# A change to a kernel

A Trainium2 kernel in raw Bass. Each change is traced through the code before it is run; then its result is given, and at the end why.

## The inputs

From the reference program:

~~~python
kernel_name = 'mk_decoder_preln_d1_seqx_r8_ef5d93'
~~~

The reference program's inputs, by name, type and shape:

~~~text
x: float32 [4, 512, 128]
ctx_1024: float32 [4, 77, 128]
L0_attn_Wq: float32 [128, 128]
L0_attn_bq: float32 [128]
L0_attn_Wk: float32 [128, 128]
L0_attn_bk: float32 [128]
L0_attn_Wv: float32 [128, 128]
L0_attn_bv: float32 [128]
L0_attn_Wo: float32 [128, 128]
L0_attn_bo: float32 [128]
L0_attn_rel_key: float32 [256, 8]
L0_xattn_Wq: float32 [128, 128]
L0_xattn_Wk: float32 [128, 128]
L0_xattn_Wv: float32 [128, 128]
L0_xattn_Wp: float32 [128, 128]
L0_xattn_bp: float32 [128]
L0_xattn_ln_g: float32 [8]
L0_xattn_ln_b: float32 [8]
L0_ffn_gate_w: float32 [8, 128]
L0_ffn_lb_bias: float32 [8]
L0_ffn_w1: float32 [8, 128, 128]
L0_ffn_w2: float32 [8, 128, 128]
L0_ffn_cfc: float32 [128, 128]
L0_ffn_cproj: float32 [128, 128]
~~~

## The kernel

This version passes the check below. Parts that the changes do not touch are left out, as marked.

~~~python
from contextlib import ExitStack
import numpy as np
import concourse.bass as bass
from concourse import mybir
F32 = mybir.dt.float32
ALU = mybir.AluOpType
ACT = mybir.ActivationFunctionType
AX_X = mybir.AxisListType.X
B, S, D = 4, 512, 128
H, HD = 16, 8
HQ = 4
M = 77
E = 8
P = 256
T = 128
TB = S // T
QT = 4
QG = 16
HH = H // 2
HALF_ROWS = HH * HD
STEPS = S // QG
BS = T // QG
SCALE = HD ** -0.5
EPS = 1e-5
RW = P + 3 * QG
# ... lines 26 to 39 stand in the diff
    for name, width in pack:
        out[name] = (at, at + width)
        at += width
    return out, at
def build(nc, x, ctx_in, pack_a, pack_b, rel_base, out):
# ... lines 45 to 51 stand in the diff
        def sem(name):
            return stack.enter_context(nc.semaphore(name))
        pa_sb = sb("pack_a_sb", [128, wide_a])
        pb_sb = sb("pack_b_sb", [128, wide_b])
        ca = {n: pa_sb[:, a:z] for n, (a, z) in cols_a.items()}
        cb = {n: pb_sb[:, a:z] for n, (a, z) in cols_b.items()}
        ident = ca["ident"]
        X = sb("X", [128, B * TB, D])
# ... lines 60 to 62 left out
        xnT = sb("xnT", [128, S])
        stat = sb("stat", [128, 6, TB * H])
# ... lines 65 to 67 left out
        V_now = sb("V_now", [128, TB, H, HQ * HD])
# ... lines 69 to 71 left out
        q_blk = sb("q_blk", [128, 2, T, HH])
        q_rel = sb("q_rel", [128, 2, T, HH])
        prob = sb("prob", [128, 4, 2, S])
        pt_even = sb("pt_even", [128, 3, H, T])
        pt_odd = sb("pt_odd", [128, 1, H, T])
        pt_diag = sb("pt_diag", [128, 2, H, T])
# ... lines 78 to 84 stand in the diff
        spread2 = sb("spread2", [128, 2, T])
        spread = spread2[:, 0, :]
# ... lines 87 to 109 stand in the diff
        relu = prob_flat[:, 0:1024].rearrange("p (a b) -> p a b", a=2)
        hidden = prob_flat[:, 1024:2048].rearrange("p (a b) -> p a b", a=2)
        rt = scratch[:, 5120:6144]
# ... lines 113 to 116 left out
        psS = stack.enter_context(nc.psum_tensor("psS", [128, 4, 512], F32))
        psT = stack.enter_context(nc.psum_tensor("psT", [128, 2, 512], F32))
        psO = stack.enter_context(nc.psum_tensor("psO", [128, 512], F32))
        psM = stack.enter_context(nc.psum_tensor("psM", [128, 512], F32))
# ... lines 121 to 128 left out
        ln_var = sem("ln_var")
        seed_log = sem("seed_log")
        seeded = sem("seeded")
        ln_done = sem("ln_done")
        bias_added = sem("bias_added")
        transposed = sem("transposed")
        psT_read = [sem("psT_read0"), sem("psT_read1")]
        psT_ready = [sem("psT_ready0"), sem("psT_ready1")]
        q_ready, k_ready = sem("q_ready"), sem("k_ready")
        qT_ready = sem("qT_ready")
        v_ready = sem("v_ready")
        q_blk_ready, q_rel_ready = sem("q_blk_ready"), sem("q_rel_ready")
        scores_ready, max_ready = sem("scores_ready"), sem("max_ready")
        scores_read = sem("scores_read")
        psO_ready, psO_read = sem("psO_ready"), sem("psO_read")
# ... lines 144 to 156 stand in the diff
        ONE = 1
        PRO = 1 + B
        UNITS = 48
        BLOCKS = B * TB
# ... lines 161 to 164 left out
        def width(blk, u):
# ... lines 166 to 182 left out
        def copies_of(g, u, i):
            blk = ORDER[g % TB]
            js = units(blk)[i]
            bank = psT[:, (first_unit[g, u] + i) % 2, :]
            out = []
            whole = [j for j in js if j < blk]
# ... lines 189 to 192 left out
            if js[-1] == blk:
                w, at = width(0, u), 256 * len(whole)
                out.append((pt_diag[0:w, g % 2, :, QG * u:QG * (u + 1)].rearrange("p (r h) i -> p r h i", r=2),
                            bank[0:w, at:at + 256].rearrange("p (r i h) -> p r h i", h=HH, r=2)))
# ... lines 197 to 217 stand in the diff
            sp.dma_start(X[:], x.rearrange("b (t p) d -> p (b t) d", p=T)).then_inc(x_loaded, 16)
            sp.dma_start(pa_sb[:], pack_a).then_inc(a_loaded, 16)
            sp.dma_start(rel[:], rel_base).then_inc(rel_base_loaded, 16)
            sp.dma_start(ctx_sb, ctx_in.rearrange("b m d -> m b d")).then_inc(ctx_loaded, 16)
            sp.dma_start(pb_sb[:], pack_b).then_inc(b_loaded, 16)
            sp.wait_ge(rel0_ready, 1)
            sp.wait_ge(rel_base_loaded, 16)
# ... lines 225 to 232 left out
            def load_queries(b, turns, slots_used):
                q_now = q_dram[bass.ds(b, 1)]
                for n, blk in turns:
                    if slots_used:
                        sp.wait_ge(q_rel_ready, b * TB + n - 1)
                    for half in range(2):
                        for i in range(QT):
                            at = HALF_ROWS * half + HD * i
                            sp.dma_start(q_rep[at:at + HD, n % 2, :, :],
                                         q_now[:, HALF_ROWS * half:HALF_ROWS * (half + 1), (blk + 1) * T:(blk + 2) * T]
                                         .rearrange("o (h d) i -> d (o h) i", d=HD)).then_inc(q_rep_loaded[n % 2], 16)
            store_queries(0)
            sp.wait_ge(q_stored, 16)
            sp.wait_ge(const_ready, 1)
            load_queries(0, blocks()[:2], False)
# ... lines 248 to 263 stand in the diff
                sp.wait_ge(e_added, (b + 1) * (E + 1) + ONE)
                sp.dma_start(out[bass.ds(b, 1)].rearrange("o (t p) d -> p (o t) d", p=T),
                             X[:, bass.ds(b * TB, TB), :]).then_inc(out_stored, 16)
            sp.wait_ge(out_stored, 16 * B)
        @block.gpsimd
        def _(pool):
            pool.sem_inc(h_sq, ONE)
            nc.gpsimd.memset(q_rep[:], 1.0).then_inc(const_ready, 1)
            nc.gpsimd.memset(V_now[:], 0.0).then_inc(const_ready, 1)
# ... lines 273 to 306 left out
            pool.wait_ge(qT_ready, 1 + ONE)
            build_queries(0, True)
            with pool.Fori(1, B) as b:
                build_queries(b, False)
            def prepare(b):
                pool.wait_ge(ln_var, b + B + 1)
# ... lines 313 to 343 stand in the diff
                    pool.wait_ge(e_ready, b * (E + 1) + max(e - 1, 0) + ONE)
                    nc.gpsimd.tensor_tensor(hidden[:, e % 2], relu[:, e % 2], relu[:, e % 2],
                                            ALU.mult).then_inc(h_sq, 1)
# ... lines 347 to 350 left out
        def _(act):
            for started in (*psT_read, scores_read, h_relu):
                act.sem_inc(started, ONE)
            def seed(i, st, groups):
                nc.scalar.activation(st[:, 3, 0:groups], st[:, 2, 0:groups], ACT.Ln).then_inc(seed_log, 1)
                act.wait_ge(seed_log, i + 1)
                nc.scalar.activation(st[:, 5, 0:groups], st[:, 3, 0:groups], ACT.Exp, scale=-0.5).then_inc(seeded, 1)
# ... lines 358 to 363 left out
            def project(b, more):
# ... lines 365 to 374 left out
                nc.scalar.activation(kT[:, bass.ds(b * S, S)], psS[:, 1, :], ACT.Identity,
                                     bias=ca["bk"]).then_inc(scores_read, 1)
# ... lines 377 to 397 left out
            for s in range(ALL_STEPS):
# ... lines 399 to 401 left out
                if s >= 4:
                    k = final_unit(s - 4)
                    act.wait_ge(psT_ready[k % 2], PRO + k // 2 + 1)
# ... lines 405 to 410 left out
                    copy_units(s - 2)
                if g and u == 5:
                    copy_inverses(g - 1)
# ... lines 414 to 474 stand in the diff
            def copy_tokens(b):
                act.wait_ge(transposed, b + 1)
                nc.scalar.activation(xnT_next, psO[:], ACT.Copy).then_inc(xn_copied, 1)
            def move_tokens(b):
                act.wait_ge(xn_copied, b + 1)
                nc.scalar.activation(xnT[:], xnT_next, ACT.Copy).then_inc(xn_moved, 1)
                act.wait_ge(g_ready, b + 1)
                nc.scalar.activation(r_exp, psM[:, 0:TB * E], ACT.Exp, scale=-1.0).then_inc(g_exp, 1)
# ... lines 483 to 499 left out
        def _(dve):
            class Chain:
                def __init__(self):
                    self.base, self.n = 0, 0
                def loop(self, i, start, per):
                    self.base, self.n, self.per = start + i * per, 0, per
                def done(self):
                    assert self.n == self.per, self.n
                def link(self, ins):
                    self.n += 1
                    ins.then_inc(vec_step, 1)
                    dve.wait_ge(vec_step, self.base + self.n)
            c = Chain()
            LN, HN = 8, 8
# ... lines 514 to 521 left out
            def ln_centre(b):
                xt = X[:, bass.ds(b * TB, TB), :]
                c.link(v.reduce_sum(stat[:, 0, 0:TB], xt, AX_X))
                c.link(v.tensor_scalar(stat[:, 4, 0:TB], stat[:, 0, 0:TB], 1.0 / D, None, ALU.mult))
                c.link(v.tensor_tensor(xc[:], xt, stat[:, 4, 0:TB].unsqueeze(2).to_broadcast([128, TB, D]),
                                       ALU.subtract))
            def ln_variance():
                c.link(v.tensor_tensor(sq[:], xc[:], xc[:], ALU.mult))
                c.link(v.reduce_sum(stat[:, 1, 0:TB], sq[:], AX_X))
                v.tensor_scalar(stat[:, 2, 0:TB], stat[:, 1, 0:TB], 1.0 / D, EPS,
                                ALU.mult, ALU.add).then_inc(ln_var, 1)
            def ln_scale(seeds, stage_used=None):
                refine(stat, TB, seeds)
                if stage_used is not None:
                    dve.wait_ge(psT_ready[1], stage_used)
                v.tensor_tensor(stage[:], xc[:], stat[:, 3, 0:TB].unsqueeze(2).to_broadcast([128, TB, D]),
                                ALU.mult).then_inc(ln_done, 1)
# ... lines 539 to 542 left out
            def head_centre(src, xc_, sq_, st, parts, groups):
# ... lines 544 to 549 left out
                v.tensor_scalar(st[:, 2, 0:groups], st[:, 1, 0:groups], 1.0 / HD, EPS,
                                ALU.mult, ALU.add).then_inc(hn_var, 1)
            def head_scale(dst, xc_, st, parts, groups, seeds):
                refine(st, groups, seeds)
                v.tensor_tensor(heads(dst), heads(xc_),
                                st[:, 3, 0:groups].unsqueeze(2).to_broadcast([parts, groups, HD]),
# ... lines 556 to 562 stand in the diff
                            ALU.subtract).then_inc(rel0_ready, 1)
            dve.wait_ge(x_loaded, 16)
            def project(b):
                dve.wait_ge(q_ready, b + 1)
                v.tensor_scalar(qT[:, bass.ds(b * S, S)], psS[:, 0, :], ca["bq"], SCALE,
                                ALU.add, ALU.mult).then_inc(qT_ready, 1)
                dve.wait_ge(psO_ready, b + 1 + ONE)
                v.tensor_tensor(V[:, bass.ds(b * TB, TB), :, :].rearrange("p t h d -> p t (h d)"),
                                psO[:].rearrange("p (t f) -> p t f", t=TB),
                                ca["bv"].unsqueeze(1).to_broadcast([128, TB, D]), ALU.add).then_inc(psO_read, 1)
# ... lines 573 to 591 left out
            def add_y(k, tile):
                dve.wait_ge(y_ready, k + 1)
                xt = X[:, bass.ds(tile, 1), :].rearrange("p o d -> p (o d)")
                v.tensor_tensor(xt, psM[:, T:2 * T], xt, ALU.add).then_inc(y_added, 1)
# ... lines 596 to 619 left out
            for s in range(ALL_STEPS):
# ... lines 621 to 629 left out
                v.tensor_reduce(neg_max[:, s % 2], psS[:, 2 * (s % 2):2 * (s % 2) + 2, 0:wide],
                                AX_X, ALU.max, negate=True).then_inc(max_ready, 1)
# ... lines 632 to 635 left out
            copy_units(ALL_STEPS - 1)
            spread_sums(BLOCKS - 1)
            finish(BLOCKS - 1)
# ... lines 639 to 706 stand in the diff
                                       psM[:, 0:TB * E].rearrange("p (t e) -> p t e", t=TB),
                                       cb["lb"].unsqueeze(1).to_broadcast([128, TB, E]), ALU.add))
                mine = r_z.unsqueeze(2).to_broadcast([128, TB * E, E])
# ... lines 710 to 713 left out
                before = cb["before"].unsqueeze(1).to_broadcast([128, TB, E * E])
# ... lines 715 to 729 left out
            def experts(b, more):
                dve.wait_ge(we_ready, 2 * b + 2)
                for e in range(E + 1):
                    dve.wait_ge(e_ready, b * (E + 1) + e + 1 + ONE)
                    dve.wait_ge(e_added, b * (E + 1) + e + ONE)
                    if e == E:
                        xt = X[:, bass.ds(b * TB, TB), :]
# ... lines 737 to 739 left out
                    for t in range(TB):
                        xt = X[:, bass.ds(b * TB + t, 1), :].rearrange("p o d -> p (o d)")
                        ins = v.scalar_tensor_tensor(out=xt, in0=psT[:, e % 2, t * T:t * T + T],
# ... lines 743 to 762 left out
        def _(pe):
            mm = nc.tensor.matmul
# ... lines 765 to 804 left out
            def project_o(k, w):
                pe.wait_ge(psO_read, PRO + k + 1)
                mm(psM[:, T:2 * T], oT[:], w, start=True, stop=True).then_inc(y_ready, 1)
# ... lines 808 to 813 left out
            def scores(s):
# ... lines 815 to 822 left out
                for c in range(QG // QT):
                    q0 = QG * u + QT * c
                    for half in range(2):
                        rows = slice(HALF_ROWS * half, HALF_ROWS * (half + 1))
# ... lines 827 to 829 left out
                for c in range(QG // QT):
# ... lines 831 to 833 left out
                    for half in range(2):
                        rows = slice(HALF_ROWS * half, HALF_ROWS * half + QT * HD + QT)
# ... lines 836 to 854 left out
            def attend_block(g, i):
                blk = ORDER[g % TB]
                if i == 0:
                    if g % TB == 0:
                        pe.wait_ge(v_ready, g // TB + 1)
                    last = final_unit(g * BS + BS - 1)
# ... lines 861 to 890 left out
            project_o(BLOCKS - 1, cb["wo"])
            pe.wait_ge(y_added, B * TB + ONE)
            pe.wait_ge(hn_done, 1)
# ... lines 894 to 974 stand in the diff
                    ins = nc.tensor.transpose(psO[:, t * T:t * T + T], stage[:, t, :], ident)
                ins.then_inc(transposed, 1)
            def gate(b):
# ... lines 978 to 1008 left out
def pack(parts, spec):
    width = sum(w for _, w in spec)
# ... lines 1011 to 1016 left out
def kernel(**inputs):
# ... lines 1018 to 1020 left out
    def rows(v):
        return np.broadcast_to(v.reshape(1, -1), (128, v.size))
    part = np.arange(128)
    head_mask = (part[:, None] // HD == np.arange(H)[None, :]).astype(np.float32)
    half_mask = (part[:, None] % HALF_ROWS // HD == np.arange(HH)[None, :]).astype(np.float32)
    in_half = part % HALF_ROWS
    query_mask = (in_half[:, None] // HD == np.arange(QT)[None, :]).astype(np.float32)
    query_mask[in_half >= QT * HD] = 0
    for half in range(2):
# ... lines 1030 to 1037 stand in the diff
    ahead = np.arange(RW)[None, :] - P - np.arange(QT)[:, None] > 0
    for half in range(2):
        rel_base[HALF_ROWS * half + QT * HD:HALF_ROWS * half + QT * HD + QT] = \
            np.where(ahead, np.float32(MASKED), np.float32(0.0))
# ... lines 1042 to 1044 left out
        "bk": a["L0_attn_bk"].reshape(D, 1), "head_mask": head_mask, "half_mask": half_mask, "query_mask": query_mask,
        "rel": a["L0_attn_rel_key"].T, "row_query": row_query, "row_head": row_head}, PACK_A)
    pack_b = pack({
        "wo": a["L0_attn_Wo"], "bo": rows(a["L0_attn_bo"]), "xwq": a["L0_xattn_Wq"].T,
# ... lines 1049 to 1055 stand in the diff
    arrays = {"x": a["x"], "ctx": a["ctx_1024"], "pack_a": pack_a, "pack_b": pack_b, "rel_base": rel_base}
    arrays = {n: np.ascontiguousarray(v) for n, v in arrays.items()}
    aps = [nc.dram_tensor(n + "_dram", v.shape, mybir.dt.from_np(v.dtype), kind="ExternalInput").ap()
           for n, v in arrays.items()]
# ... lines 1060 to 1063 left out
~~~

## The check

Each version is built for the chip and then run in the instruction-level simulator with its race detector on. The run must end, and the outputs must be finite and agree with the reference within bounds. A version can fail by a data race, a semaphore race, a deadlock, NaN or inf, wrong values, a read of memory that it has not written, or a refusal by the build. The simulator fills memory that was never written with NaN and refuses most reads of bytes that still belong to an earlier tile.

## Change 1, to the kernel above

~~~diff
--- before.py
+++ after.py
@@ -26,14 +26,11 @@
 MASKED = -(2.0 ** 100)
 XG = 4
 XW = H * M
-XC = -(-XW // T)
-TAIL = XW - (XC - 1) * T
-GROUPS = [list(range(g, min(g + 4, XC))) for g in range(0, XC, 4)]
 PACK_A = [("ident", T), ("wq", D), ("wk", D), ("wv", D), ("bv", D), ("bq", 1), ("bk", 1),
           ("head_mask", H), ("half_mask", HH), ("query_mask", QT), ("rel", P), ("row_query", QG),
           ("row_head", HALF_ROWS)]
 PACK_B = [("wo", D), ("bo", D), ("xwq", D), ("xwk", D), ("xwv", D), ("xwp", D), ("xbp", D),
-          ("ln_g", 1), ("ln_b", 1), ("chunk_head", XC * H), ("gate", E), ("lb", E), ("before", E * E),
+          ("ln_g", 1), ("ln_b", 1), ("sum_cols", HQ * XG * HD), ("max_rows", XG * M), ("gate", E), ("lb", E), ("before", E * E),
           ("w1", (E + 1) * D), ("w2", (E + 1) * D)]
 def columns(pack):
     at, out = 0, {}
@@ -45,7 +42,6 @@
     cols_a, wide_a = columns(PACK_A)
     cols_b, wide_b = columns(PACK_B)
     q_dram = nc.dram_tensor("q_scratch", (B, D, T + S), F32, kind="Internal").ap()
-    v_dram = nc.dram_tensor("v_scratch", (B, H, M, HD), F32, kind="Internal").ap()
     with ExitStack() as stack:
         def sb(name, shape):
             return stack.enter_context(nc.sbuf_tensor(name, shape, F32))
@@ -78,7 +74,6 @@
         pt_full = [pt_even, pt_odd]
         ctx_k = sb("ctx_k", [M, B * D])
         ctx_v = sb("ctx_v", [M, B * D])
-        v_rows = sb("v_rows", [128, B, XC, HD])
         neg_max = sb("neg_max", [128, 2, 2])
         row_sum = sb("row_sum", [128, 2, 2 * BS])
         row_inv = sb("row_inv", [128, 2 * BS])
@@ -87,23 +82,23 @@
         oT = sb("oT", [128, T])
         rec = sb("rec", [128, T])
         prob_flat = prob[:].rearrange("p a b c -> p (a b c)")
-        x_flat = [prob_flat[:, i * XW:(i + 1) * XW] for i in range(2)]
-        x_prob = [prob_flat[:, i * H * M:(i + 1) * H * M].rearrange("p (h j) -> p h j", h=H)
-                  for i in range(2)]
         diag_flat = pt_diag[:].rearrange("p a h i -> p (a h i)")
-        x_pT = [a.rearrange("p (c i) -> p c i", c=XC) for a in
-                (pt_odd[:].rearrange("p a h i -> p (a h i)")[:, 0:XC * T], diag_flat[:, XC * T:2 * XC * T])]
-        x_v = diag_flat[:, 0:XC * T].rearrange("p (c f) -> p c f", c=XC)
-        x_key = q_blk[:].rearrange("p a b c -> p (a b c)")[:, 0:H * M].rearrange("p (h j) -> p h j", h=H)
+        odd_flat = pt_odd[:].rearrange("p a h i -> p (a h i)")
+        x_pT = [prob_flat[0:M, i * XG * S:(i + 1) * XG * S].rearrange("p (g i) -> p g i", g=XG) for i in range(2)]
+        x_key = [a.rearrange("p (h j) -> p h j", h=H) for a in
+                 (q_blk[:].rearrange("p a b c -> p (a b c)")[:, 0:XW], q_rel[:].rearrange("p a b c -> p (a b c)")[:, 0:XW],
+                  diag_flat[:, 0:XW], diag_flat[:, XW:2 * XW])]
+        x_max, x_oT, x_rec = (diag_flat[:, 2 * XW + i * S:2 * XW + (i + 1) * S] for i in range(3))
+        x_qT = [odd_flat[:, i * S:(i + 1) * S] for i in range(B)]
         scratch = pt_even[:].rearrange("p a b c -> p (a b c)")
         names, at = {}, 0
-        for name, rows, width in (("x_q", 128, 512), ("x_qT", 128, 512), ("x_q2", 128, 512), ("ctx", M, 512),
+        for name, rows, width in (("x_q", 128, 512), ("x_shift0", 128, 512), ("x_q2", 128, 512), ("ctx", M, 512),
                                   ("ctxT", 128, B * M), ("k_c", M, 512), ("k_sq", M, 512),
-                                  ("khT", 128, B * M), ("k_stat", M, 384), ("x_max", 128, H), ("x_sum", 128, H)):
+                                  ("khT", 128, B * M), ("k_stat", M, 384), ("x_shift1", 128, 512)):
             names[name] = scratch[0:rows, at:at + width]
             at += width
-        x_q, x_qT, x_q2, ctxT, k_c, k_sq, khT, x_max, x_sum = (
-            names[n] for n in ("x_q", "x_qT", "x_q2", "ctxT", "k_c", "k_sq", "khT", "x_max", "x_sum"))
+        x_q, x_q2, ctxT, k_c, k_sq, khT = (names[n] for n in ("x_q", "x_q2", "ctxT", "k_c", "k_sq", "khT"))
+        x_shift = [names["x_shift0"], names["x_shift1"]]
         ctx_sb = names["ctx"].rearrange("p (b d) -> p b d", b=B)
         k_stat = names["k_stat"].rearrange("p (a b) -> p a b", a=6)
         xnT_next = qT[:, 0:S]
@@ -144,13 +139,20 @@
         spread_ready, sums_ready = sem("spread_ready"), sem("sums_ready")
         y_ready, y_added = sem("y_ready"), sem("y_added")
         c_tr, c_copied, c_kv = sem("c_tr"), sem("c_copied"), sem("c_kv")
-        ctx_v_stored, v_rows_loaded = sem("ctx_v_stored"), sem("v_rows_loaded")
         kh_tr, kh_copied = sem("kh_tr"), sem("kh_copied")
         hn_var, hn_done = sem("hn_var"), sem("hn_done")
         ctx_v_copied = sem("ctx_v_copied")
         rec_copied = sem("rec_copied")
-        x_key_ready, x_v_ready = sem("x_key_ready"), sem("x_v_ready")
-        xs_ready, xs_shifted, xs_exp = sem("xs_ready"), sem("xs_shifted"), sem("xs_exp")
+        x_key_ready, x_v_ready, x_max_cleared = sem("x_key_ready"), sem("x_v_ready"), sem("x_max_cleared")
+        x_tokens_ready, x_tokens_read = sem("x_tokens_ready"), sem("x_tokens_read")
+        x_queries_ready, x_queries_read = sem("x_queries_ready"), sem("x_queries_read")
+        x_qT_ready, x_qT_read = sem("x_qT_ready"), sem("x_qT_read")
+        x_probe_ready, x_probe_read = sem("x_probe_ready"), sem("x_probe_read")
+        x_shift_ready, x_shift_read = sem("x_shift_ready"), sem("x_shift_read")
+        xs_ready, xs_exp = sem("xs_ready"), sem("xs_exp")
+        x_summed, x_weighted = sem("x_summed"), sem("x_weighted")
+        x_rec_ready, x_o_read = sem("x_rec_ready"), sem("x_o_read")
+        x_y_ready, x_added = sem("x_y_ready"), sem("x_added")
         xn_copied, xn_moved = sem("xn_copied"), sem("xn_moved")
         g_ready, g_exp, we_ready = sem("g_ready"), sem("g_exp"), sem("we_ready")
         h_ready, h_relu, h_sq, e_ready, e_added = sem("h_ready"), sem("h_relu"), sem("h_sq"), sem("e_ready"), sem("e_added")
@@ -197,21 +199,7 @@
             return out
         def tile_of(g):
             return g // TB * TB + ORDER[g % TB]
-        NG = len(GROUPS)
-        assert NG * TB % 2 == 0
-        AFTER = PRO + B * UNITS // 2
-        FIRST = (AFTER + 2, AFTER + 1)
-        PER = (NG * TB // 2 + 2, NG * TB // 2 + 1)
-        def bank(t, g):
-            return (NG * t + g) % 2
-        def group_at(b, t, g):
-            last = isinstance(b, int) and b == B - 1
-            late = 0 if last else (int(t >= 1) + int(t >= 3), int(t >= 2))[bank(t, g)]
-            return FIRST[bank(t, g)] + b * PER[bank(t, g)] + (NG * t + g) // 2 + late
-        def front_at(b, i):
-            if b is None:
-                return AFTER + i // 2
-            return FIRST[i % 2] + b * PER[i % 2] + (-(-NG // 2), NG, -(-3 * NG // 2) + 1)[i]
+        PROBES = 2 * TB
         block = stack.enter_context(nc.Block())
         @block.sync
         def _(sp):
@@ -248,16 +236,7 @@
             with sp.Fori(1, B) as b:
                 store_queries(b)
             sp.wait_ge(q_stored, 16 * B)
-            sp.wait_ge(ctx_v_copied, 1)
-            sp.dma_start(v_dram.rearrange("b h j d -> j (b h) d"),
-                         ctx_v[:].rearrange("j (g d) -> j g d", d=HD)).then_inc(ctx_v_stored, 16)
             load_queries(0, blocks()[2:], True)
-            sp.wait_ge(ctx_v_stored, 16)
-            for b in range(B):
-                v_all = v_dram[b].rearrange("h j d -> (h j) d")
-                sp.dma_start(v_rows[:, b, 0:XC - 1, :],
-                             v_all[0:(XC - 1) * T].rearrange("(c p) d -> p c d", p=T)).then_inc(v_rows_loaded, 16)
-                sp.dma_start(v_rows[0:TAIL, b, XC - 1, :], v_all[(XC - 1) * T:XW]).then_inc(v_rows_loaded, 16)
             with sp.Fori(1, B) as b:
                 load_queries(b, blocks(), True)
             with sp.Fori(0, B) as b:
@@ -313,31 +292,27 @@
                 nc.gpsimd.tensor_tensor(X[:, bass.ds(b * TB, TB), :], X[:, bass.ds(b * TB, TB), :],
                                         cb["xbp"].unsqueeze(1).to_broadcast([128, TB, D]),
                                         ALU.add).then_inc(bias_added, 1)
-            def element(b, more):
-                if not (isinstance(b, int) and b == 0):
-                    pool.wait_ge(xs_ready, b * TB)
-                nc.gpsimd.tensor_tensor(x_key, khT[:, bass.ds(b * M, M)].unsqueeze(1).to_broadcast([128, H, M]),
+            def copy_values():
+                pool.wait_ge(ctx_v_copied, 1)
+                pool.wait_ge(psO_ready, PRO + BLOCKS)
+                for i in range(HQ):
+                    ins = nc.gpsimd.tensor_copy(
+                        V_now[0:M].rearrange("p t (q r) c -> p t q r c", r=HQ)[:, :, :, i, i * HD:i * HD + HD],
+                        ctx_v[:].rearrange("p (t q r d) -> p t q r d", t=B, r=HQ, d=HD)[:, :, :, i, :])
+                ins.then_inc(x_v_ready, 1)
+            def mask_keys(b):
+                nc.gpsimd.tensor_tensor(x_key[b], khT[:, b * M:b * M + M].unsqueeze(1).to_broadcast([128, H, M]),
                                         ca["head_mask"].unsqueeze(2).to_broadcast([128, H, M]),
                                         ALU.mult).then_inc(x_key_ready, 1)
-                pool.wait_ge(psO_ready, PRO + B * TB + b * TB)
-                for rows, cs in ((T, slice(0, XC - 1)), (TAIL, slice(XC - 1, XC))):
-                    n = cs.stop - cs.start
-                    nc.gpsimd.tensor_tensor(
-                        x_v[0:rows, cs].rearrange("p c (h d) -> p c h d", d=HD),
-                        v_rows[0:rows, bass.ds(b, 1), cs, :].rearrange("p o c d -> p (o c) d")
-                        .unsqueeze(2).to_broadcast([rows, n, H, HD]),
-                        cb["chunk_head"][0:rows].rearrange("p (c h) -> p c h", h=H)[:, cs]
-                        .unsqueeze(3).to_broadcast([rows, n, H, HD]),
-                        ALU.mult).then_inc(x_v_ready, 1)
-                if more:
-                    prepare(b + 1)
+            pool.wait_ge(psO_ready, PRO + BLOCKS)
+            nc.gpsimd.memset(x_max, 0.0).then_inc(x_max_cleared, 1)
+            pool.wait_ge(kh_copied, 1)
+            mask_keys(0)
             prepare(0)
-            pool.wait_ge(kh_copied, 1)
-            pool.wait_ge(v_rows_loaded, 2 * B * 16)
-            element(0, True)
-            with pool.Fori(1, B - 1) as b:
-                element(b, True)
-            element(B - 1, False)
+            copy_values()
+            for b in range(1, B):
+                mask_keys(b)
+                prepare(b)
             def experts(b, more):
                 for e in range(E + 1):
                     pool.wait_ge(h_relu, b * (E + 1) + e + 1 + ONE)
@@ -414,61 +389,68 @@
             copy_units(ALL_STEPS - 2)
             copy_units(ALL_STEPS - 1)
             copy_inverses(BLOCKS - 1)
-            def front_copy(b, i, dst):
-                n = front_at(b, i)
-                act.wait_ge(psT_ready[i % 2], n + 1)
-                if i == 2:
-                    ins = nc.scalar.activation(dst, psT[:, i % 2, :], ACT.Identity, scale=cb["ln_g"], bias=cb["ln_b"])
-                else:
-                    ins = nc.scalar.activation(dst, psT[:, i % 2, :], ACT.Copy)
-                ins.then_inc(psT_read[i % 2], 1)
             act.wait_ge(kh_tr, 1)
             nc.scalar.activation(khT, psM[:, 0:B * M], ACT.Identity, scale=cb["ln_g"],
                                  bias=cb["ln_b"]).then_inc(kh_copied, 1)
-            act.wait_ge(ln_var, B + 1)
-            seed(B + 1, stat, TB)
-            front_copy(None, 0, xnT[:])
-            front_copy(None, 1, x_q2)
-            act.wait_ge(hn_var, 2)
-            seed(B + 2, stat, TB * H)
-            front_copy(None, 2, x_qT)
-            def x_exp(b, t):
-                act.wait_ge(xs_shifted, b * TB + t + 1 + ONE)
-                nc.scalar.activation(x_prob[t % 2], x_prob[t % 2], ACT.Exp).then_inc(xs_exp, 1)
-            def element(b, more):
-                for t in range(TB):
-                    if more and t == 1:
-                        front_copy(b, 0, xnT[:])
-                    act.wait_ge(psO_ready, PRO + B * TB + b * TB + t - 1)
-                    for g, chunks in enumerate(GROUPS):
-                        act.wait_ge(psT_ready[bank(t, g)], group_at(b, t, g) + 1)
-                        whole = len(chunks) - (chunks[-1] == XC - 1)
-                        ps = psT[:, bank(t, g), :].rearrange("p (c i) -> p c i", i=T)
-                        ins = nc.scalar.activation(x_pT[t % 2][:, chunks[0]:chunks[0] + whole, :],
-                                                   ps[:, 0:whole, :], ACT.Copy)
-                        if whole < len(chunks):
-                            ins = nc.scalar.activation(x_pT[t % 2][0:TAIL, XC - 1, :], ps[0:TAIL, whole, :], ACT.Copy)
-                        ins.then_inc(psT_read[bank(t, g)], 1)
-                    if t == 0:
-                        act.wait_ge(ln_var, B + b + 2)
-                        seed(b * 2 + B + 3, stat, TB)
-                    if more and t == 1:
-                        front_copy(b, 1, x_q2)
-                    if more and t == 2:
-                        act.wait_ge(hn_var, b + 3)
-                        seed(b * 2 + B + 4, stat, TB * H)
-                    if t + 1 < TB:
-                        x_exp(b, t + 1)
-                    elif more:
-                        x_exp(b + 1, 0)
-                    act.wait_ge(sums_ready, BLOCKS + b * TB + t + 1)
-                    nc.scalar.activation(rec[:], psM[:, 0:T], ACT.Copy).then_inc(rec_copied, 1)
-                    if more and t == 2:
-                        front_copy(b, 2, x_qT)
-            x_exp(0, 0)
-            with act.Fori(0, B - 1) as b:
-                element(b, True)
-            element(B - 1, False)
+            def copy_tokens_x(f):
+                act.wait_ge(x_tokens_ready, f + 1)
+                if f:
+                    act.wait_ge(x_queries_ready, f)
+                nc.scalar.activation(xnT[:], psT[:, 0, :], ACT.Copy).then_inc(x_tokens_read, 1)
+            def copy_queries(f):
+                act.wait_ge(x_queries_ready, f + 1)
+                if f:
+                    act.wait_ge(hn_var, f + 1)
+                nc.scalar.activation(x_q2, psT[:, 1, :], ACT.Copy).then_inc(x_queries_read, 1)
+            def copy_heads(f):
+                act.wait_ge(x_qT_ready, f + 1)
+                nc.scalar.activation(x_qT[f], psT[:, 0, :], ACT.Identity, scale=cb["ln_g"],
+                                     bias=cb["ln_b"]).then_inc(x_qT_read, 1)
+            def copy_shift(f):
+                act.wait_ge(x_shift_ready, f + 1)
+                if f > 1:
+                    act.wait_ge(xs_ready, TB * (f - 1))
+                nc.scalar.activation(x_shift[f % 2], psT[:, 1, :], ACT.Copy).then_inc(x_shift_read, 1)
+            def seed_tokens(i, f):
+                act.wait_ge(ln_var, B + f + 1)
+                seed(i, stat, TB)
+            def seed_heads(i, f):
+                act.wait_ge(hn_var, f + 2)
+                seed(i, stat, TB * H)
+            def x_exp(n):
+                act.wait_ge(xs_ready, n + 1)
+                if n > 1:
+                    act.wait_ge(x_weighted, n - 1)
+                nc.scalar.activation(x_pT[n % 2], psS[0:M], ACT.Exp).then_inc(xs_exp, 1)
+            seed_tokens(B + 1, 0)
+            copy_tokens_x(0)
+            seed_tokens(B + 2, 1)
+            copy_queries(0)
+            copy_tokens_x(1)
+            seed_heads(B + 3, 0)
+            copy_heads(0)
+            copy_queries(1)
+            seed_heads(B + 4, 1)
+            copy_heads(1)
+            copy_shift(0)
+            for b in range(B):
+                x_exp(b * HQ)
+                if b + 2 < B:
+                    seed_tokens(B + 5 + 2 * b, b + 2)
+                x_exp(b * HQ + 1)
+                if b + 2 < B:
+                    copy_tokens_x(b + 2)
+                if b == B - 1:
+                    seed_tokens(B + 1 + 2 * B, B)
+                x_exp(b * HQ + 2)
+                if b + 2 < B:
+                    copy_queries(b + 2)
+                    seed_heads(B + 6 + 2 * b, b + 2)
+                x_exp(b * HQ + 3)
+                if b + 2 < B:
+                    copy_heads(b + 2)
+                if b + 1 < B:
+                    copy_shift(b + 1)
             def seed_experts(b):
                 act.wait_ge(ln_var, 2 * B + b + 1)
                 seed(b + 3 * B + 1, stat, TB)
@@ -556,7 +538,7 @@
                                 ALU.mult).then_inc(hn_done, 1)
             def heads(ap):
                 return ap.rearrange("p (g d) -> p g d", d=HD)
-            for started in (qT_ready, psO_read, y_added, xs_shifted, e_added):
+            for started in (qT_ready, psO_read, y_added, e_added):
                 dve.sem_inc(started, ONE)
             dve.wait_ge(a_loaded, 16)
             v.tensor_scalar(rel0[:], ca["rel"][0:HD, :], ca["rel"][0:HD, 0:1], None,
@@ -639,68 +621,98 @@
             add_y(BLOCKS - 1, tile_of(BLOCKS - 1))
             c.done()
             xc_flat, sq_flat = (a[:].rearrange("p t d -> p (t d)") for a in (xc, sq))
-            def queries_centre(b):
-                dve.wait_ge(psT_read[1], front_at(b, 1) + 1)
+            START = LN * B + HN + TB * B
+            c.loop(0, START, B * (LN + HN) + LN)
+            def tokens_scale(i, f):
+                if f:
+                    dve.wait_ge(x_tokens_ready, f)
+                ln_scale(i)
+            def heads_centre(f):
+                dve.wait_ge(x_queries_read, f + 1)
                 head_centre(x_q2, xc_flat, sq_flat, stat, 128, TB * H)
-            START = LN * B + HN + TB * B
-            c.loop(0, START, LN + HN)
+            def heads_scale(i, f):
+                if f:
+                    dve.wait_ge(x_qT_ready, f)
+                head_scale(x_q, xc_flat, stat, 128, TB * H, i)
+            def probe(f, j):
+                t, pair = divmod(j, 2)
+                dve.wait_ge(x_probe_ready, f * PROBES + j + 1)
+                if f and j == 0:
+                    dve.wait_ge(x_shift_ready, f)
+                v.tensor_reduce(x_max[:, t * T:t * T + T].rearrange("p (g c) -> p g c", c=XG * HD)
+                                [:, 2 * pair:2 * pair + 2, 0:XG],
+                                psT[:, :, 0:XG * M].rearrange("p g (h j) -> p g h j", h=XG),
+                                AX_X, ALU.max, negate=True).then_inc(x_probe_read, 1)
+            def x_finish(b):
+                dve.wait_ge(x_summed, b + 1)
+                if b:
+                    dve.wait_ge(x_o_read, b)
+                v.reciprocal(x_rec, psM[:]).then_inc(x_rec_ready, 1)
+                dve.wait_ge(x_weighted, HQ * (b + 1))
+                dve.wait_ge(x_rec_ready, b + 1)
+                if b:
+                    dve.wait_ge(x_y_ready, b)
+                v.tensor_tensor(x_oT, psO[:], x_rec, ALU.mult).then_inc(x_o_read, 1)
+            def x_add(b):
+                dve.wait_ge(x_y_ready, b + 1)
+                dve.wait_ge(bias_added, B + b + 1)
+                xt = X[:, b * TB:(b + 1) * TB, :]
+                v.tensor_tensor(xt, psT[:, 0, :].rearrange("p (t d) -> p t d", t=TB), xt, ALU.add).then_inc(x_added, 1)
+            dve.wait_ge(x_max_cleared, 1)
             ln_centre(0)
             ln_variance()
-            ln_scale(B + 1)
-            queries_centre(None)
-            head_scale(x_q, xc_flat, stat, 128, TB * H, B + 2)
+            tokens_scale(B + 1, 0)
+            ln_centre(1)
+            ln_variance()
+            tokens_scale(B + 2, 1)
+            heads_centre(0)
+            heads_scale(B + 3, 0)
+            probe(0, 0)
+            probe(0, 1)
+            heads_centre(1)
+            probe(0, 2)
+            probe(0, 3)
+            heads_scale(B + 4, 1)
+            for j in range(4, PROBES):
+                probe(0, j)
+            for b in range(B):
+                more, front = b + 1 < B, b + 2 < B
+                if more:
+                    probe(b + 1, 0)
+                if front:
+                    ln_centre(b + 2)
+                    ln_variance()
+                if more:
+                    probe(b + 1, 1)
+                if b:
+                    x_finish(b - 1)
+                if more:
+                    probe(b + 1, 2)
+                if front:
+                    tokens_scale(B + 5 + 2 * b, b + 2)
+                if more:
+                    probe(b + 1, 3)
+                if b:
+                    x_add(b - 1)
+                if more:
+                    probe(b + 1, 4)
+                if front:
+                    heads_centre(b + 2)
+                if more:
+                    probe(b + 1, 5)
+                    probe(b + 1, 6)
+                if front:
+                    heads_scale(B + 6 + 2 * b, b + 2)
+                if more:
+                    probe(b + 1, 7)
+                if not more:
+                    ln_centre(0)
+                    ln_variance()
+                    tokens_scale(B + 1 + 2 * B, B)
+            x_finish(B - 1)
+            x_add(B - 1)
             c.done()
-            START += LN + HN
-            def shift(b, t):
-                dve.wait_ge(xs_ready, b * TB + t + 1)
-                sc = psS[:, :, 0:XG * M].rearrange("p g (h j) -> p g h j", h=XG)
-                c.link(v.tensor_reduce(x_max, sc, AX_X, ALU.max, negate=True))
-                v.tensor_tensor(x_prob[t % 2].rearrange("p (g h) j -> p g h j", h=XG), sc,
-                                x_max.rearrange("p (g h) -> p g h", h=XG).unsqueeze(3)
-                                .to_broadcast([128, H // XG, XG, M]), ALU.add).then_inc(xs_shifted, 1)
-            def element(b, more):
-                for t in range(TB):
-                    k = B * TB + b * TB + t
-                    if t == 0:
-                        ln_centre(b + 1 if more else 0)
-                        ln_variance()
-                    if t + 1 < TB:
-                        shift(b, t + 1)
-                    elif more:
-                        shift(b + 1, 0)
-                    dve.wait_ge(xs_exp, b * TB + t + 1)
-                    c.link(v.reduce_sum(x_sum, x_prob[t % 2], AX_X))
-                    c.link(v.reciprocal(x_sum, x_sum))
-                    v.tensor_copy(spread[:].rearrange("p (h d) -> p h d", h=H),
-                                  x_sum.unsqueeze(2).to_broadcast([128, H, HD])).then_inc(spread_ready, 1)
-                    if t:
-                        add_y(k - 1, b * TB + t - 1)
-                    if t == 0:
-                        ln_scale(b * 2 + B + 3)
-                    if t == 2 and more:
-                        head_scale(x_q, xc_flat, stat, 128, TB * H, b * 2 + B + 4)
-                    dve.wait_ge(rec_copied, BLOCKS + b * TB + t + 1)
-                    dve.wait_ge(psO_ready, PRO + k + 1)
-                    v.tensor_tensor(oT[:], psO[:, 0:T], rec[:], ALU.mult).then_inc(psO_read, 1)
-                    if t == 0 and more:
-                        dve.wait_ge(bias_added, B + b + 2)
-                    if t == 1 and more:
-                        queries_centre(b)
-                add_y(B * TB + b * TB + TB - 1, b * TB + TB - 1)
-            c.loop(0, START, 1)
-            shift(0, 0)
-            c.done()
-            START += 1
-            dve.wait_ge(bias_added, B + 1)
-            with dve.Fori(0, B - 1) as b:
-                c.loop(b, START, 3 * TB + LN + HN)
-                element(b, True)
-                c.done()
-            START += (B - 1) * (3 * TB + LN + HN)
-            c.loop(0, START, 3 * TB - 1 + LN)
-            element(B - 1, False)
-            c.done()
-            START += 3 * TB - 1 + LN
+            START += B * (LN + HN) + LN
             def route(b):
                 dve.wait_ge(g_exp, b + 1)
                 c.link(v.tensor_tensor(r_z.rearrange("p (t e) -> p t e", t=TB),
@@ -894,81 +906,132 @@
             for b in range(B):
                 ins = nc.tensor.transpose(psM[:, b * M:b * M + M], ctx_k[:, b * D:b * D + D], ident[0:M, 0:M])
             ins.then_inc(kh_tr, 1)
-            def front_tokens(b, k):
-                pe.wait_ge(ln_done, B + k + 1)
-                pe.wait_ge(psT_read[0], front_at(b, 0))
+            def front_tokens(f):
+                pe.wait_ge(ln_done, B + f + 1)
                 for t in range(TB):
                     ins = nc.tensor.transpose(psT[:, 0, t * T:t * T + T], stage[:, t, :], ident)
-                ins.then_inc(psT_ready[0], 1)
-            def front_queries(b):
-                pe.wait_ge(psT_read[0], front_at(b, 0) + 1)
-                pe.wait_ge(psT_read[1], front_at(b, 1))
+                ins.then_inc(x_tokens_ready, 1)
+            def front_queries(f):
+                pe.wait_ge(x_tokens_read, f + 1)
                 for t in range(TB):
                     ins = mm(psT[:, 1, t * D:t * D + D], xnT[:, t * T:t * T + T], cb["xwq"], start=True, stop=True)
-                ins.then_inc(psT_ready[1], 1)
-            def front_transpose(b, k):
-                pe.wait_ge(hn_done, k + 2)
-                pe.wait_ge(psT_read[0], front_at(b, 2))
+                ins.then_inc(x_queries_ready, 1)
+            def front_heads(f):
+                pe.wait_ge(hn_done, f + 2)
                 for t in range(TB):
                     ins = nc.tensor.transpose(psT[:, 0, t * T:t * T + T], x_q[:, t * T:t * T + T], ident)
-                ins.then_inc(psT_ready[0], 1)
-            front_tokens(None, 0)
-            front_queries(None)
-            front_transpose(None, 0)
+                ins.then_inc(x_qT_ready, 1)
+            def probe(f, j):
+                t, pair = divmod(j, 2)
+                if j == 0:
+                    pe.wait_ge(x_qT_read, f + 1)
+                    pe.wait_ge(x_key_ready, f + 1)
+                pe.wait_ge(x_probe_read, f * PROBES + j)
+                for i in range(2):
+                    g = 2 * pair + i
+                    rows = slice(g * XG * HD, (g + 1) * XG * HD)
+                    ins = mm(psT[:, i, 0:XG * M], x_qT[f][rows, t * T:t * T + T],
+                             x_key[f][rows, g * XG:g * XG + XG, :].rearrange("p h j -> p (h j)"), start=True, stop=True)
+                ins.then_inc(x_probe_ready, 1)
+            def shift(f):
+                pe.wait_ge(x_probe_read, (f + 1) * PROBES)
+                for t in range(TB):
+                    ins = nc.tensor.transpose(psT[:, 1, t * T:t * T + T], x_max[:, t * T:t * T + T], ident)
+                ins.then_inc(x_shift_ready, 1)
+            def x_scores(n):
+                b, r = divmod(n, HQ)
+                pe.wait_ge(xs_exp, n)
+                for g in range(XG):
+                    rows = slice(g * XG * HD, (g + 1) * XG * HD)
+                    mm(psS[0:M, g, :], x_key[b][rows, g * XG + r, :], x_qT[b][rows, :], start=True, stop=False)
+                if r == 0:
+                    pe.wait_ge(x_shift_read, b + 1)
+                for g in range(XG):
+                    rows = slice(g * XG * HD, (g + 1) * XG * HD)
+                    ins = mm(psS[0:M, g, :], cb["max_rows"][rows, r * M:r * M + M], x_shift[b % 2][rows, :],
+                             start=False, stop=True)
+                ins.then_inc(xs_ready, 1)
+            def x_weigh(n):
+                b, r = divmod(n, HQ)
+                pe.wait_ge(xs_exp, n + 1)
+                if n == 0:
+                    pe.wait_ge(x_v_ready, 1)
+                if r == 0:
+                    pe.wait_ge(x_rec_ready, b)
+                for q in range(HQ):
+                    ins = mm(psM[32 * q:32 * q + 32, :], cb["sum_cols"][0:M, 32 * r:32 * r + 32], x_pT[n % 2][:, q, :],
+                             start=(r == 0), stop=(r == HQ - 1))
+                if r == HQ - 1:
+                    ins.then_inc(x_summed, 1)
+                if r == 0:
+                    pe.wait_ge(x_o_read, b)
+                for q in range(HQ):
+                    ins = mm(psO[32 * q:32 * q + 32, :], V_now[0:M, b, HQ * q + r, :], x_pT[n % 2][:, q, :],
+                             start=(r == 0), stop=(r == HQ - 1))
+                ins.then_inc(x_weighted, 1)
+            def x_project(b):
+                pe.wait_ge(x_o_read, b + 1)
+                for t in range(TB):
+                    ins = mm(psT[:, 0, t * D:t * D + D], x_oT[:, t * T:t * T + T], cb["xwp"], start=True, stop=True)
+                ins.then_inc(x_y_ready, 1)
+            front_tokens(0)
+            front_queries(0)
+            front_tokens(1)
             pe.wait_ge(kh_copied, 1)
-            def x_scores(b, t, queries_copied=None):
-                if t == 0:
-                    pe.wait_ge(x_key_ready, b + 1)
-                    pe.wait_ge(psT_read[0], queries_copied)
-                pe.wait_ge(xs_shifted, b * TB + t + ONE)
-                for g in range(H // XG):
-                    rows = slice(g * XG * HD, (g + 1) * XG * HD)
-                    ins = mm(psS[:, g, 0:XG * M], x_qT[rows, t * T:t * T + T],
-                             x_key[rows, g * XG:g * XG + XG, :].rearrange("p h j -> p (h j)"),
-                             start=True, stop=True)
-                ins.then_inc(xs_ready, 1)
-            def element(b, more):
-                for t in range(TB):
-                    k = B * TB + b * TB + t
-                    if t + 1 < TB:
-                        x_scores(b, t + 1)
-                    elif more:
-                        x_scores(b + 1, 0, front_at(b, 2) + 1)
-                    if t == 1 and more:
-                        front_tokens(b, b + 1)
-                    pe.wait_ge(xs_exp, b * TB + t + 1)
-                    for g, chunks in enumerate(GROUPS):
-                        pe.wait_ge(psT_read[bank(t, g)], group_at(b, t, g))
-                        for i, ch in enumerate(chunks):
-                            rows = TAIL if ch == XC - 1 else T
-                            ins = nc.tensor.transpose(psT[0:rows, bank(t, g), i * T:i * T + T],
-                                                      x_flat[t % 2][:, ch * T:ch * T + rows], ident)
-                        ins.then_inc(psT_ready[bank(t, g)], 1)
-                    if t:
-                        project_o(k - 1, cb["xwp"])
-                    if t == 1 and more:
-                        front_queries(b)
-                    if t == 0:
-                        pe.wait_ge(x_v_ready, 2 * b + 2)
-                    pe.wait_ge(psO_read, PRO + k)
-                    for g, chunks in enumerate(GROUPS):
-                        pe.wait_ge(psT_read[bank(t, g)], group_at(b, t, g) + 1)
-                        for ch in chunks:
-                            rows = TAIL if ch == XC - 1 else T
-                            ins = mm(psO[:, 0:T], x_v[0:rows, ch, :], x_pT[t % 2][0:rows, ch, :],
-                                     start=(ch == 0), stop=(ch == XC - 1))
-                    ins.then_inc(psO_ready, 1)
-                    pe.wait_ge(spread_ready, k + 1)
-                    pe.wait_ge(y_added, k + ONE)
-                    nc.tensor.transpose(psM[:, 0:T], spread[:], ident).then_inc(sums_ready, 1)
-                    if t == 2 and more:
-                        front_transpose(b, b + 1)
-                project_o(B * TB + b * TB + TB - 1, cb["xwp"])
-            x_scores(0, 0, AFTER + 2)
-            with pe.Fori(0, B - 1) as b:
-                element(b, True)
-            element(B - 1, False)
-            pe.wait_ge(y_added, 2 * B * TB + ONE)
+            pe.wait_ge(x_tokens_read, 2)
+            front_heads(0)
+            pe.wait_ge(x_queries_read, 1)
+            probe(0, 0)
+            probe(0, 1)
+            pe.wait_ge(x_probe_read, 2)
+            front_queries(1)
+            pe.wait_ge(x_queries_read, 2)
+            for j in range(2, 6):
+                probe(0, j)
+            pe.wait_ge(x_probe_read, 6)
+            front_heads(1)
+            pe.wait_ge(x_qT_read, 2)
+            probe(0, 6)
+            probe(0, 7)
+            shift(0)
+            for b in range(B):
+                more, front = b + 1 < B, b + 2 < B
+                for r in range(HQ):
+                    n = b * HQ + r
+                    x_scores(n)
+                    if more:
+                        if r == 0:
+                            pe.wait_ge(x_shift_read, b + 1)
+                        if r == 2 and b:
+                            pe.wait_ge(x_added, b)
+                        if r == 2 and front:
+                            pe.wait_ge(x_tokens_read, b + 3)
+                        if r == 3 and front:
+                            pe.wait_ge(x_queries_read, b + 3)
+                        probe(b + 1, 2 * r)
+                    if n:
+                        x_weigh(n - 1)
+                    if more:
+                        probe(b + 1, 2 * r + 1)
+                    if r == 1:
+                        if more:
+                            pe.wait_ge(x_probe_read, (b + 1) * PROBES + 4)
+                        if b:
+                            x_project(b - 1)
+                        if front:
+                            if b:
+                                pe.wait_ge(x_added, b)
+                            front_tokens(b + 2)
+                    if r == 2 and front:
+                        pe.wait_ge(x_probe_read, (b + 1) * PROBES + 6)
+                        front_queries(b + 2)
+                    if r == 3 and more:
+                        shift(b + 1)
+                        if front:
+                            front_heads(b + 2)
+            x_weigh(B * HQ - 1)
+            x_project(B - 1)
+            pe.wait_ge(x_added, B)
             def front_experts(b):
                 pe.wait_ge(ln_done, 2 * B + b + 1)
                 for t in range(TB):
@@ -1030,8 +1093,9 @@
         query_mask[HALF_ROWS * half + QT * HD:HALF_ROWS * half + QT * HD + QT] = np.eye(QT)
     before = np.broadcast_to((np.arange(E)[None, :] < np.arange(E)[:, None]).astype(np.float32).reshape(1, -1),
                              (128, E * E))
-    row = np.arange(XC)[None, :] * T + part[:, None]
-    chunk_head = (row[:, :, None] // M == np.arange(H)).astype(np.float32).reshape(128, XC * H)
+    sum_cols = np.broadcast_to((np.arange(XG * HD)[None, :] // HD == np.arange(HQ)[:, None]).astype(np.float32)
+                               .reshape(1, -1), (M, HQ * XG * HD))
+    max_rows = np.repeat((part[:, None] % (XG * HD) == np.arange(XG)[None, :]).astype(np.float32), M, axis=1)
     row_query = (part[:, None] // HH == np.arange(QG)[None, :]).astype(np.float32)
     row_head = (part[:, None] % HH == np.arange(HALF_ROWS)[None, :] // HD).astype(np.float32)
     rel_base = np.zeros((128, RW), np.float32)
@@ -1049,7 +1113,7 @@
         "xwk": a["L0_xattn_Wk"].T, "xwv": a["L0_xattn_Wv"].T, "xwp": a["L0_xattn_Wp"].T,
         "xbp": rows(a["L0_xattn_bp"]), "ln_g": np.tile(a["L0_xattn_ln_g"], H).reshape(D, 1),
         "ln_b": np.tile(a["L0_xattn_ln_b"], H).reshape(D, 1), "gate": a["L0_ffn_gate_w"].T,
-        "lb": rows(a["L0_ffn_lb_bias"]), "before": before, "chunk_head": chunk_head,
+        "lb": rows(a["L0_ffn_lb_bias"]), "before": before, "sum_cols": sum_cols, "max_rows": max_rows,
         "w1": np.concatenate([w.T for w in a["L0_ffn_w1"]] + [a["L0_ffn_cfc"].T], axis=1),
         "w2": np.concatenate([w.T for w in a["L0_ffn_w2"]] + [a["L0_ffn_cproj"].T], axis=1)}, PACK_B)
     nc = bacc.Bacc("TRN2", target_bir_lowering=False, num_devices=1)
~~~

### Trace

1. Hunks in order.
 - Constants: `XC`, `TAIL`, `GROUPS` go. `PACK_B` swaps `chunk_head` for `sum_cols` (128) and `max_rows` (308).
 - `v_dram` and `v_rows` go.
 - Aliases: `x_pT` in `prob`; `x_key` in `q_blk`, `q_rel`, `pt_diag`; `x_max`, `x_oT`, `x_rec` in `pt_diag`; `x_qT` in `pt_odd`; `x_shift` in `scratch`.
 - Semaphores: separate ones for tokens, queries, heads, probe, shift, sums, output.
 - `group_at` and `front_at` go; `PROBES = 8`.
 - SP: the value round trip through DRAM goes.
 - Pool: `copy_values`, `mask_keys`, memset of `x_max`.
 - ACT: front copies, `x_exp(n)`, unrolled.
 - DVE: `sem_inc` of `xs_shifted` goes; `probe`, `x_finish`, `x_add`, new order.
 - PE: `probe`, `shift`, `x_scores`, `x_weigh`, `x_project`, new order.
 - Host: `sum_cols`, `max_rows` built and packed.

2. Sizes. `prob_flat` has 4096 columns and `x_pT` uses 2·4·512 = 4096. `diag_flat` has 4096; use ends at 2464 + 1536 = 4000. `odd_flat` has 2048 = 4·512. `q_blk` and `q_rel` have 2048 each against 1232. `x_shift1` covers 4072 to 4584 of 6144, below `rt` at 5120. Per partition, `v_rows` frees 1280 bytes and `pack_b` grows by 276·4 = 1104. Space shrinks.

3. Are the matmul shapes legal and right? The probe gives 128 × 308 in one bank, under 512. `x_scores` gives 77 × 512, with row tile g in bank g, so no two row tiles share a bank; the Trainium skill's PSUM page makes that sharing the hazard. In `x_weigh` the four outputs start at partitions 0, 32, 64, 96, one quadrant each, and `start=(r == 0)` opens each quadrant's group once. Row 32g+r of the transposed `x_max` holds head 4g+r, which is the row `max_rows` selects. The arithmetic holds.

4. Pool writes over old buffers. `pool.wait_ge(psO_ready, PRO + BLOCKS)` precedes the memset, the key masks and the value copies, so attention has read `pt_diag`, `q_blk`, `q_rel` and `V_now`. DVE takes `x_max_cleared` before its first probe. Off-diagonal columns of `V_now` rely on the initial memset; the self-attention fill of `V_now` is left out.

5. Do the removed `psT_read` waits expose `front_tokens(0)`? The last attention blocks multiply the copied `pt` tiles, so PE must already be behind those copies; the exact waits are in left-out lines. Seeds run B+1 to B+8, then B+1+2B = 13, which meets `seed_experts(b)` at b+13 for b from 1. `ln_done` reaches 9 = 2B+1 for `front_experts(0)`. These counters agree.

6. Prologue by hand.
 - PE: `front_tokens(0)`, `front_queries(0)`, `front_tokens(1)`, wait `x_tokens_read` 2, `front_heads(0)`, wait `x_queries_read` 1, `probe(0,0)`, `probe(0,1)`, wait `x_probe_read` 2, `front_queries(1)`, wait `x_queries_read` 2.
 - ACT: `copy_queries(1)` needs `x_queries_ready` 2 and `hn_var` 2; both arrive.
 - DVE: after probe 1 comes `heads_centre(1)` on `x_queries_read` 2, which arrives. Here PE sends the queries after probe 1 and DVE consumes them after probe 1: same position.
 - Then PE runs probes 2 to 5, waits for 6, and issues `front_heads(1)`. DVE runs probes 2, 3, `heads_scale`, then 4 to 7. `heads_scale` needs only `x_qT_ready` 1 and the seed, which ACT gives after `copy_queries(1)`. Probes 6, 7 and `shift(0)` follow. `x_probe_read` is 8, `x_queries_read` is 2, `x_qT_read` is 2.

7. Main loop, b = 0, r = 0 and 1. PE issues `x_scores(0)`, waits `x_shift_read` 1, then `probe(1,0)` and `probe(1,1)`. DVE answers with `ln_centre(2)` between them. At r = 1 PE issues `x_scores(1)`, `probe(1,2)`, `x_weigh(0)`, `probe(1,3)`, then waits `x_probe_read` for `(b + 1) * PROBES + 4` = 12. DVE does probe 2, `tokens_scale(B+5, 2)` (its seed follows `x_exp(0)` on ACT), then probe 3, giving 12. `front_tokens(2)` goes out and ACT copies it after `x_exp(1)`, so `x_tokens_read` is 3.

8. b = 0, r = 2. PE issues `x_scores(2)`, passes `x_tokens_read` 3, then `probe(1,4)`, `x_weigh(1)`, `probe(1,5)`. The last needs `x_probe_read` 8+5 = 13, which DVE's probe 4 supplies. Next come
 `pe.wait_ge(x_probe_read, (b + 1) * PROBES + 6)` and `front_queries(b + 2)`.
 The wait asks for 14, that is DVE's `probe(1, 5)` complete. Where is it in DVE's order?

9. DVE for b = 0 runs `probe(b + 1, 4)`, then `heads_centre(b + 2)`, then `probe(b + 1, 5)`. `heads_centre(2)` starts with `dve.wait_ge(x_queries_read, f + 1)`, so it asks for 3. Only `copy_queries` increments this semaphore: calls 0 and 1 have given 2. Could another source give the third? The printed `sem_inc` lists on ACT and DVE do not name it. ACT's `copy_queries(2)` waits `x_queries_ready` 3, and that increment is on `front_queries(2)`.

10. The cycle: DVE waits for `x_queries_read` 3 before probe 5; ACT waits for PE's `front_queries(2)`; PE waits for `x_probe_read` 14, which needs DVE's probe 5. DVE's count stands at 13. Each queue handles its waits in order, so nothing passes. An off-by-one in the count? `probe(1, j)` brings the value to 8+j+1, so probe 4 gives 13 and probe 5 gives 14. The cycle is real, and independent of timing.

11. Other places briefly. `copy_shift(f)` waits `xs_ready` 4(f−1), which covers batch f−2's last read of `x_shift[f % 2]`. `x_exp(n)` waits `x_weighted` n−1 before reusing `x_pT[n % 2]`. `x_add(b)` waits `bias_added` B+b+1. For r = 3, `front_heads(b + 2)` follows all probes while DVE's `heads_scale` precedes probe 7, but that scale needs only the earlier `x_qT_ready` and the seed, which rests on r = 2 work ahead of probe 7, so it adds no cycle.

12. Forecast: no earlier race or refusal shows in the printed lines, and the cycle of steps 8 to 10 is met on every schedule in the first trip of the cross-attention loop. PE, ACT and DVE should stop there, with `x_probe_read` at 13 and `x_queries_read` at 2.

Verdict before the run: it deadlocks (chance of passing: 3 in 100).

### Result

The version deadlocked.

~~~text
DeadlockException: Deadlock detected!
simulate(): machine quiescent with 14 timeline(s) still parked — deadlock:
  Core 0: DVE waits for ACT, ACT waits for PE, PE waits for DVE.
  The program has branches, so an instruction said to be still to come may never run.
  Core 0: DVE is stuck at I-2448 (TensorReduce, kernel.py:527): x_queries_read (Sem153) is 2 and must be >= 3. ACT I-1311 (Activation, kernel.py:404) would add 1, but comes 1 instruction after I-1310, where ACT is stuck; 1 more instruction would add to it.
  Core 0: ACT is stuck at I-1310 (Event
~~~

## Trying a fix

Step 10 found this. The message's `x_queries_read` 2, wanted 3, is DVE stuck in `heads_centre(2)`; ACT's pending increment is `copy_queries(2)`. The text is cut at ACT's entry. The repair must put `probe(b + 1, 5)` first on DVE, because PE's wait for 14 protects bank 1.

~~~diff
--- before.py
+++ after.py
@@ -697,8 +697,9 @@
                 if more:
                     probe(b + 1, 4)
+                if more:
+                    probe(b + 1, 5)
                 if front:
                     heads_centre(b + 2)
                 if more:
-                    probe(b + 1, 5)
                     probe(b + 1, 6)
                 if front:
~~~

Probe 5 brings `x_probe_read` to 14, so `front_queries(2)` and `copy_queries(2)` can run before `heads_centre(2)` needs 3. For b = 1 the counts are 22 and 4. PE holds probe 6 behind `x_queries_read`, matching the new DVE order. Link counts, seed order and space stay. The main risk is a race or wrong value that the deadlock hid in later batches or left-out lines; the printed waits recount cleanly, so passing is likely. Chance of passing: 87 in 100.

The patched version passed the check.

The run confirms that the reordered pass gets through every batch and agrees with the reference; the patched version was not run on a chip. The patch cures the cycle and keeps PE's wait for bank 1. It changes only the order of `heads_centre(b + 2)` and probe 5 on DVE. The claim before the run that the repair must use this order was too strong: PE could instead send `front_queries` ahead of probe 5, with its wait for `x_probe_read` lowered by one and the wait for `x_queries_read` moved ahead of probe 5; that was not run.

## Why change 1 failed

One engine takes its waits in program order, so an increment placed behind a blocked wait does not come until that wait is met. Before the change, PE's `front_queries` in the loop waited only for `psT_read`, which ACT's copies raise there, and for no count that DVE raises there. A chip would hang too (not run). The Trainium skill's page on hangs lists an unsatisfiable set of semaphore waits as a usual cause.

The trace in hindsight. Steps 8 to 10 decided it, and their numbers hold. The deadlock report settles that PE, ACT and DVE get through the prologue of step 6 as far as this loop. Step 4 left the self-attention fill of `V_now` open and step 5 rested on left-out waits of the last attention blocks. The report does not settle the first, while the patched version keeps both places unchanged and passes in the simulator.

To carry over. When a change interleaves a software pipeline by hand across engines, write each engine's order for one trip side by side. Check that no increment a producer waits for, directly or through another engine, stands behind the consumer's wait for what that producer is to write.
